# A change to a kernel

A Trainium2 kernel in raw Bass. Each change is traced through the code before it is run; then its result is given, and at the end why.

## The inputs

From the reference program:

~~~python
kernel_name = 'mk_gnn_preln_d4_gnn_r8_113cc4'
~~~

The reference program's inputs, by name, type and shape:

~~~text
x: float32 [12500, 64]
src: int32 [400000]
dst: int32 [400000]
edge_weight: float32 [400000]
L0_gnn_W1: float32 [128, 64]
L0_gnn_b1: float32 [64]
L0_gnn_W2: float32 [64, 64]
L0_gnn_b2: float32 [64]
L1_gnn_W: float32 [64, 64]
L1_gnn_b: float32 [64]
L2_gnn_W1: float32 [128, 64]
L2_gnn_b1: float32 [64]
L2_gnn_W2: float32 [128, 64]
L2_gnn_b2: float32 [64]
L3_gnn_W_self: float32 [64, 64]
L3_gnn_b_self: float32 [64]
L3_gnn_W_neigh: float32 [64, 64]
L3_gnn_b_neigh: float32 [64]
~~~

## The kernel

This version passes the check below.

~~~python
import concourse.bass as bass
from concourse import mybir
from contextlib import ExitStack
N, E, D = 12500, 400000, 64
P = 128
TILES = -(-N // P)
ROWS = P * TILES
LANE = E // P
K = 25
R = 5
BLOCKS = LANE // K
ITERS = BLOCKS // R
HG = 5
HBUF = 5
CHUNK = 25
PIVOTS = LANE // CHUNK
NT = 7
NGROUPS = TILES // NT
ACC_SETS, ACC_PER_SET = 2, 5
FULL = 3.4028234663852886e38
LAST_ROWS = N - (P - 1) * TILES
BEYOND = 2.0 * E
def build(nc, x, src, dst, edge_weight, l0_w1, l0_b1, l0_w2, l0_b2, l1_w, l1_b,
          l2_w1, l2_b1, l2_w2, l2_b2, l3_ws, l3_bs, l3_wn, l3_bn, out):
    f32, bf16, i32 = mybir.dt.float32, mybir.dt.bfloat16, mybir.dt.int32
    ALU, ACT, AX = mybir.AluOpType, mybir.ActivationFunctionType, mybir.AxisListType
    assert N <= ROWS and E == P * LANE and LANE == K * R * ITERS and BLOCKS == R * ITERS
    ctx = ExitStack()
    with ctx:
        def sb(name, shape, dt=f32):
            return ctx.enter_context(nc.sbuf_tensor(name, shape, dt))
        def ps(name, shape):
            return ctx.enter_context(nc.psum_tensor(name, shape, f32))
        sems = {}
        def sem(name):
            if name not in sems:
                sems[name] = ctx.enter_context(nc.semaphore(name))
            return sems[name]
        def dram(name, shape, dt=f32):
            return nc.dram_tensor(name, shape, dt).ap()
        tab_edge_a = dram("tab_edge_a", (ROWS, D))
        tab_edge_b = dram("tab_edge_b", (ROWS, D))
        tab_gcn = dram("tab_gcn", (ROWS, D))
        tab_hop1 = dram("tab_hop1", (ROWS, D))
        tab_hop2 = dram("tab_hop2", (ROWS, D))
        tab_last = dram("tab_last", (ROWS, D))
        edge_rows = dram("edge_rows", (E, D))
        first_rows = dram("first_rows", (E, D))
        accs = [dram(f"acc{k}", (ROWS + P, D)) for k in range(ACC_SETS * ACC_PER_SET)]
        X = sb("X", [P, TILES, D])
        HM = sb("HM", [P, TILES, 2 * D])
        H, M = HM[:, :, 0:D], HM[:, :, D:2 * D]
        dst_f = sb("dst_f", [P, LANE])
        limit = dst_f
        keep = sb("keep", [P, LANE])
        ring = sb("ring", [P, R, K, D])
        fill = sb("fill", [P, R, K, D])
        idx = sb("idx", [P, R, K], i32)
        idx2 = sb("idx2", [P, R, K], i32)
        wblk = sb("wblk", [P, R, K])
        mblk = sb("mblk", [P, 2, K])
        srcf = sb("srcf", [P, K])
        dupc = sb("dupc", [P, K])
        dup1 = sb("dup1", [P, K])
        dup2 = sb("dup2", [P, K])
        dupjunk = sb("dupjunk", [P, 2, 4, P], bf16)
        hT = sb("hT", [P, 2, 512])
        eqw = sb("eqw", [P, 2, 4, P])
        oh_q = sb("oh_q", [P, HBUF, HG, P], bf16)
        oh_r = sb("oh_r", [P, HBUF, HG, TILES], bf16)
        hq, hr, ht = (sb(n, [P, PIVOTS]) for n in ("hq", "hr", "ht"))
        hi = sb("hi", [P, PIVOTS], i32)
        pivot = sb("pivot", [P, PIVOTS])
        ident = sb("ident", [P, P])
        before = sb("before", [P, P])
        earlier = sb("earlier", [P, P])
        iota_i = sb("iota_i", [P, P], i32)
        iota_b = sb("iota_b", [P, P], bf16)
        colp_i = sb("colp_i", [P, 2], i32)
        lane0 = sb("lane0", [P, 1])
        spare = sb("spare", [P, 1])
        ones = sb("ones", [P, TILES])
        w_ab = sb("w_ab", [D, 2 * D])
        w_diag = sb("w_diag", [P, P])
        w_gcn = sb("w_gcn", [D, D])
        w_hop1 = sb("w_hop1", [P, D])
        w_hop2 = sb("w_hop2", [P, D])
        node_f = sb("node_f", [P, TILES + 1])
        node_i = sb("node_i", [P, TILES + 1], i32)
        chunk_f = sb("chunk_f", [P, TILES + 1])
        chunk_i = sb("chunk_i", [P, TILES + 1], i32)
        edge0 = sb("edge0", [P, TILES + 1])
        w_lastT = sb("w_lastT", [D, 2 * D])
        w_last = sb("w_last", [P, D])
        bias = {n: sb("bias_" + n, [P, D]) for n in ("e1", "e2", "gcn", "hop1", "hop2", "last", "last2")}
        stat = {n: sb("stat_" + n, [P, TILES]) for n in
                ("mean", "var", "rstd", "deg", "has", "incl", "nsrc", "ndst", "inv", "tmp")}
        eps = sb("eps", [P, 1])
        start_i = sb("start_i", [P, TILES], i32)
        end_i = sb("end_i", [P, TILES], i32)
        fix_i = sb("fix_i", [P, 1], i32)
        first_i = sb("first_i", [P, 1], i32)
        prev_i = sb("prev_i", [P, 1], i32)
        col = {n: sb("col_" + n, [P, 1]) for n in
               ("first", "prev", "cnt", "cont", "whole", "k", "contL", "offs", "tot")}
        krow = sb("krow", [D, P])
        krowL = sb("krowL", [D, P])
        carryT = sb("carryT", [D, P + 1])
        tail = sb("tail", [P, D])
        fixrow = sb("fixrow", [P, D])
        zero_row = sb("zero_row", [P, D])
        lane_init = sb("lane_init", [P, D])
        tp = [ps(f"tp{k}", [P, 512]) for k in range(2)]
        om = [ps(f"om{k}", [P, 512]) for k in range(2)]
        hist = ps("hist", [P, TILES])
        pa = ps("pa", [P, P])
        pb = ps("pb", [P, P])
        chunks = ring[:, :, :, :].rearrange("p r k f -> p (r k) f")
        lanes = lambda a: a.rearrange("(p c) -> p c", p=P)
        lrows = lambda a: a.rearrange("(p c) f -> p c f", p=P)
        nrows = lambda a: a.rearrange("(p t) f -> p t f", p=P)
        src_l, dst_l, w_l = lanes(src), lanes(dst), lanes(edge_weight)
        flat = lambda a: a.rearrange("p a b -> p (a b)")
        brow = lambda b: b.rearrange("(a n) -> a n", a=1).partition_broadcast(P)
        def wait(e, name, n):
            if not (isinstance(n, int) and n <= 0):
                e.wait_ge(sem(name), n)
        def gate(e):
            e.sem_inc(sem("gate_" + e.engine.name), 1)
        def loop(e, body):
            body(0)
            with e.Fori(1, ITERS) as i:
                body(i)
        class Chain:
            def __init__(self, e, name):
                self.e, self.name, self.n = e, name, 0
            def __call__(self, ins):
                self.n += 1
                ins.then_inc(sem(self.name), 1)
                self.e.wait_ge(sem(self.name), self.n)
            def clear(self):
                self.e.sem_clear(sem(self.name))
                self.n = 0
        def bcast(ap2, n=D):
            return ap2.unsqueeze(2).broadcast_to([P, ap2.shape[1], n])
        def brow3(b, n):
            return b.unsqueeze(1).broadcast_to([P, n, D])
        SUB = [range(a, min(a + 4, NT)) for a in range(0, NT, 4)]
        assert len(SUB) % 2 == 0 and TILES == NT * NGROUPS
        MM = {n: k * NGROUPS * len(SUB) for k, n in enumerate(("ab", "gcn", "hop1", "hop2", "last"))}
        def batches(name, g):
            return [(MM[name] + g * len(SUB) + q, q % 2, [g * NT + t for t in ts]) for q, ts in enumerate(SUB)]
        def mm_tensor(e, name, g, c0, c1, rhs, m):
            kd = c1 - c0
            for n, u, ts in batches(name, g):
                wait(e, "mm_copied", n - 1)
                for k, t in enumerate(ts):
                    last = e.transpose(tp[u][0:kd, k * P:(k + 1) * P], HM[:, t, c0:c1], ident[:, :])
                last.then_inc(sem("mm_turned"), 1)
                wait(e, "mm_copied", n + 1)
                wait(e, "mm_taken", n - 1)
                for k, t in enumerate(ts):
                    last = e.matmul(om[u][:, k * m:(k + 1) * m], hT[0:kd, u, k * P:(k + 1) * P],
                                    rhs, start=True, stop=True)
                last.then_inc(sem("mm_done"), 1)
        def mm_scalar(e, name, g, kd):
            for n, u, ts in batches(name, g):
                wait(e, "mm_turned", n + 1)
                wait(e, "mm_done", n - 1)
                e.activation(hT[0:kd, u, 0:len(ts) * P], tp[u][0:kd, 0:len(ts) * P], ACT.Copy)\
                    .then_inc(sem("mm_copied"), 1)
        def mm_vector(e, name, g, m, take):
            for n, u, ts in batches(name, g):
                wait(e, "mm_done", n + 1)
                take(om[u][:, 0:len(ts) * m].rearrange("p (n m) -> p n m", n=len(ts)), ts[0], len(ts))\
                    .then_inc(sem("mm_taken"), 1)
            e.wait_ge(sem("mm_taken"), n + 1)
        def norm_vector(e, chain, l, g):
            ts = slice(g * NT, (g + 1) * NT)
            xs, h, m = X[:, ts, :], H[:, ts, :], M[:, ts, :]
            mean, var, rstd = (stat[n][:, ts] for n in ("mean", "var", "rstd"))
            chain(e.tensor_reduce(out=mean, in_=xs, op=ALU.add, axis=AX.X))
            chain(e.tensor_scalar(mean, mean, 1.0 / D, None, ALU.mult))
            chain(e.tensor_tensor(h, xs, bcast(mean), ALU.subtract))
            chain(e.tensor_tensor(m, h, h, ALU.mult))
            e.tensor_reduce(out=var, in_=m, op=ALU.add, axis=AX.X).then_inc(sem("var"), 1)
            e.wait_ge(sem("std"), l * NGROUPS + g + 1)
            chain(e.reciprocal(rstd, rstd))
            chain(e.scalar_tensor_tensor(out=h, in0=h, scalar=0.0, in1=bcast(rstd), op0=ALU.max, op1=ALU.mult))
        def norm_scalar(e, l, g):
            ts = slice(g * NT, (g + 1) * NT)
            e.wait_ge(sem("var"), l * NGROUPS + g + 1)
            e.activation(stat["rstd"][:, ts], stat["var"][:, ts], ACT.Sqrt, bias=eps[:, 0:1], scale=1.0 / D)\
                .then_inc(sem("std"), 1)
        def divide(e, chain, val, n):
            q, r, t, ti = hq[:, 0:n], hr[:, 0:n], ht[:, 0:n], hi[:, 0:n]
            chain(e.tensor_scalar(ti, val, 1.0 / TILES, None, ALU.mult))
            chain(e.tensor_copy(q, ti))
            chain(e.scalar_tensor_tensor(out=r, in0=q, scalar=-float(TILES), in1=val, op0=ALU.mult, op1=ALU.add))
            chain(e.tensor_scalar(t, r, 0.0, None, ALU.is_lt))
            chain(e.tensor_tensor(q, q, t, ALU.subtract))
            chain(e.scalar_tensor_tensor(out=r, in0=t, scalar=float(TILES), in1=r, op0=ALU.mult, op1=ALU.add))
            chain(e.tensor_scalar(t, r, float(TILES), None, ALU.is_ge))
            chain(e.tensor_tensor(q, q, t, ALU.add))
            chain(e.scalar_tensor_tensor(out=r, in0=t, scalar=-float(TILES), in1=r, op0=ALU.mult, op1=ALU.add))
        def onehots(e, name, base, groups):
            for g in range(groups):
                k = g % HBUF
                wait(e, name + "_used", base + g - HBUF + 1)
                for c in range(HG):
                    j = g * HG + c
                    e.tensor_scalar(oh_q[:, k, c, :], iota_b[:, :], hq[:, j:j + 1], None, ALU.is_equal)
                    last = e.tensor_scalar(oh_r[:, k, c, :], iota_b[:, 0:TILES], hr[:, j:j + 1], None, ALU.is_equal)
                last.then_inc(sem(name + "_made"), 1)
        def count_tensor(e, name, base, groups, first):
            for g in range(groups):
                k = g % HBUF
                wait(e, name + "_made", base + g + 1)
                for c in range(HG):
                    last = e.matmul(hist[:, :], oh_q[:, k, c, :], oh_r[:, k, c, :],
                                    start=first and g == 0 and c == 0, stop=c == HG - 1,
                                    skip_group_check=True)
                last.then_inc(sem(name + "_used"), 1)
        PGRP = PIVOTS // HG
        def gather_slot(e, l, i, r, table):
            wait(e, f"indexed{r}", i * 16 + (l * 16 * ITERS + 16))
            gate(e)
            for j in range(K):
                e.indirect_dma_start(out=ring[:, r, j, :], out_offset=None, in_=table[:, :],
                                     in_offset=bass.IndirectOffsetOnAxis(ap=idx[:, r, j:j + 1], axis=0))\
                    .then_inc(sem(f"gathered{l}_{r}"), 16)
        def pass_index(e, l, i, r):
            wait(e, f"gathered{l}_{r}", i * (16 * K))
            gate(e)
            wait(e, "scanned", l * BLOCKS if isinstance(i, int) else i * R + (l * BLOCKS + r - R + 2))
            gate(e)
            wait(e, f"stored{r}", i * 16 + l * 16 * ITERS)
            gate(e)
            e.dma_start(idx[:, r, :], src_l[:, bass.ds((i * R + r) * K, K)]).then_inc(sem(f"indexed{r}"), 16)
        def pass_store(e, l, i, r):
            wait(e, "scanned", i * R + (l * BLOCKS + r + 1))
            e.dma_start(lrows(edge_rows)[:, bass.ds((i * R + r) * K, K), :], ring[:, r, :, :])\
                .then_inc(sem(f"stored{r}"), 16)
        def load_masks(e, chain, i, r):
            chain(e.tensor_copy(mblk[:, 0, :], keep[:, bass.ds((i * R + r) * K, K)]))
        def scan_columns(e, chain, buf, b, r, mask, op0, op1, cols, other=None):
            for n, j in enumerate(cols):
                prev = buf[:, r, j - 1, :] if j else buf[:, (r - 1) % R, K - 1, :]
                if isinstance(b, int) and b + j == 0:
                    prev = zero_row[:, :]
                this = buf[:, r, j, :] if other is None else other[:, n * D:(n + 1) * D]
                chain(e.scalar_tensor_tensor(out=buf[:, r, j, :], in0=prev, scalar=mask[:, j:j + 1],
                                             in1=this, op0=op0, op1=op1))
        def sum_pass_vector(e, l):
            chain = Chain(e, "v_loop")
            def body(i):
                for r in range(R):
                    load_masks(e, chain, i, r)
                    wait(e, f"gathered{l}_{r}", i * (16 * K) + 16 * K)
                    scan_columns(e, chain, ring, i * R + r, r, mblk[:, 0, :], ALU.mult, ALU.add, range(K))
                    chain.clear()
                    e.sem_inc(sem("scanned"), 1)
            loop(e, body)
        def fix_tensor(e, l):
            e.wait_ge(sem("tailed"), l + 1)
            e.transpose(pa[0:D, 0:P], tail[:, :], ident[:, :]).then_inc(sem("tail_turned"), 1)
            e.wait_ge(sem("carried"), l + 1)
            e.transpose(pb[:, 0:D], carryT[:, 0:P], ident[0:D, 0:D]).then_inc(sem("carry_turned"), 1)
        def fix_vector(e, chain, l, op0, op1, row, colc):
            e.tensor_copy(tail[:, :], ring[:, R - 1, K - 1, :]).then_inc(sem("tailed"), 1)
            chain(e.memset(M, 0.0))
            e.sem_inc(sem("cleared"), 1)
            e.wait_ge(sem("tail_turned"), l + 1)
            e.tensor_tensor_scan(out=carryT[:, 1:P + 1], data0=row[:, :], data1=pa[0:D, 0:P], initial=0.0,
                                 op0=op0, op1=op1).then_inc(sem("carried"), 1)
            e.wait_ge(sem("carry_turned"), l + 1)
            e.wait_ge(sem("fix_read"), 16 * (l + 1))
            e.scalar_tensor_tensor(out=fixrow[:, :], in0=pb[:, 0:D], scalar=colc[:, 0:1], in1=fixrow[:, :],
                                   op0=op0, op1=op1).then_inc(sem("fix_made"), 1)
        def fix_gpsimd(e, l):
            for r in range(R):
                e.wait_ge(sem(f"stored{r}"), 16 * ITERS * (l + 1))
            e.indirect_dma_start(out=fixrow[:, :], out_offset=None, in_=edge_rows[:, :],
                                 in_offset=bass.IndirectOffsetOnAxis(ap=fix_i[:, 0:1], axis=0))\
                .then_inc(sem("fix_read"), 16)
            e.wait_ge(sem("fix_made"), l + 1)
            e.indirect_dma_start(out=edge_rows[:, :], out_offset=bass.IndirectOffsetOnAxis(ap=fix_i[:, 0:1], axis=0),
                                 in_=fixrow[:, :], in_offset=None).then_inc(sem("fix_written"), 16)
            e.wait_ge(sem("fix_written"), 16 * (l + 1))
            e.wait_ge(sem("cleared"), l + 1)
            for t in range(TILES):
                e.indirect_dma_start(out=M[:, t, :], out_offset=None, in_=edge_rows[:, :],
                                     in_offset=bass.IndirectOffsetOnAxis(ap=end_i[:, t:t + 1], axis=0),
                                     bounds_check=E - 1, oob_is_err=False).then_inc(sem(f"node_rows{t // NT}"), 16)
        def first_rows_gpsimd(e, k, table):
            for t in range(TILES):
                e.indirect_dma_start(out=first_rows[:, :],
                                     out_offset=bass.IndirectOffsetOnAxis(ap=start_i[:, t:t + 1], axis=0),
                                     in_=H[:, t, :], in_offset=None,
                                     bounds_check=E - 1, oob_is_err=False).then_inc(sem(f"placed{k}"), 16)
            e.indirect_dma_start(out=lane_init[:, :], out_offset=None, in_=table[:, :],
                                 in_offset=bass.IndirectOffsetOnAxis(ap=first_i[:, 0:1], axis=0))\
                .then_inc(sem(f"lane_read{k}"), 16)
        def lane_start_sync(e, k):
            e.wait_ge(sem(f"placed{k}"), 16 * TILES)
            e.wait_ge(sem(f"lane_read{k}"), 16)
            e.dma_start(lrows(first_rows)[:, 0, :], lane_init[:, :]).then_inc(sem(f"lane_placed{k}"), 16)
            e.wait_ge(sem(f"lane_placed{k}"), 16)
        def load_fill(e, l, i, r):
            if not isinstance(i, int):
                wait(e, f"filled{l}", i * R + (r - R + 2))
                gate(e)
            e.dma_start(fill[:, r, :, :], lrows(first_rows)[:, bass.ds((i * R + r) * K, K), :])\
                .then_inc(sem(f"first{l}_{r}"), 16)
        MAXQ = [list(range(a, min(a + 8, K))) for a in range(0, K, 8)]
        NQ = len(MAXQ)
        assert NQ % 2 == 0
        def pairs(cols):
            return [cols[a:a + 2] for a in range(0, len(cols), 2)]
        LASTQ = [list(range(a, min(a + 4, K))) for a in range(0, K, 4)]
        NL = len(LASTQ)
        def back(q):
            return next(m for m in range(1, NL + 1) if (q - m if q >= m else q - m + NL) % 2 == q % 2)
        GROUPS = R * K // ACC_PER_SET
        SET_GROUPS = [len(range(s, GROUPS, ACC_SETS)) for s in range(ACC_SETS)]
        def wait_slot_added(e, i, r):
            if not (isinstance(i, int) and i == 0):
                for s in range(ACC_SETS):
                    upto = len(range(s, (r + 1) * K // ACC_PER_SET, ACC_SETS))
                    wait(e, f"added{s}", i * (16 * ACC_PER_SET * SET_GROUPS[s])
                         - 16 * ACC_PER_SET * (SET_GROUPS[s] - upto))
        def acc_buf(g, k):
            t = (ring if g % 2 else fill)[:, :, :, :].rearrange("p r k f -> p (r k) f")
            return t[:, k * NT:(k + 1) * NT, :]
        block = ctx.enter_context(nc.Block())
        def store_table(e, l, table):
            for g in range(NGROUPS):
                ts = slice(g * NT, (g + 1) * NT)
                e.wait_ge(sem("table_made"), (l - 1) * NGROUPS + g + 1)
                e.dma_start(nrows(table)[:, ts, :], H[:, ts, :]).then_inc(sem(f"tab{l}"), 16)
        @block.sync
        def _(e):
            e.dma_start(keep[:, :].bitcast(i32), dst_l).then_inc(sem("dst_in"), 16)
            e.wait_ge(sem("const"), 1)
            e.dma_start(prev_i[1:P, :], dst_l[0:P - 1, LANE - 1:LANE], allow_slow_non_contiguous=True)\
                .then_inc(sem("dst_in"), 16)
            e.wait_ge(sem("x_padded"), 1)
            e.dma_start(X[0:P - 1, :, :], x[0:(P - 1) * TILES, :].rearrange("(p t) f -> p t f", t=TILES))\
                .then_inc(sem("x_in"), 16)
            e.dma_start(X[P - 1:P, 0:LAST_ROWS, :], x[(P - 1) * TILES:N, :].rearrange("(p t) f -> p t f", p=1))\
                .then_inc(sem("x_in"), 16)
            for tile, w in ((w_ab[:, 0:D], l0_w1[0:D, :]), (w_ab[:, D:2 * D], l0_w1[D:2 * D, :]),
                            (w_gcn[:, :], l1_w[:, :]), (w_hop1[:, :], l2_w1[:, :]), (w_hop2[:, :], l2_w2[:, :]),
                            (w_lastT[:, 0:D], l3_ws[:, :]), (w_lastT[:, D:2 * D], l3_wn[:, :]),
                            *((bias[n][:, :], brow(b)) for n, b in (
                                ("e1", l0_b1), ("e2", l0_b2), ("gcn", l1_b), ("hop1", l2_b1), ("hop2", l2_b2),
                                ("last", l3_bs), ("last2", l3_bn)))):
                e.dma_start(tile, w).then_inc(sem("w_in"), 16)
            e.wait_ge(sem("diag_clear"), 1)
            e.dma_start(w_diag[0:D, 0:D], l0_w2[:, :]).then_inc(sem("w_in"), 16)
            e.dma_start(w_diag[D:P, D:P], l0_w2[:, :]).then_inc(sem("w_in"), 16)
            for r in range(R):
                pass_index(e, 0, 0, r)
            for g in range(NGROUPS):
                ts = slice(g * NT, (g + 1) * NT)
                e.wait_ge(sem("ab_made"), g + 1)
                e.dma_start(nrows(tab_edge_b)[:, ts, :], M[:, ts, :]).then_inc(sem("tab0"), 16)
            e.dma_start(nrows(tab_edge_a), H).then_inc(sem("tab_a"), 16)
            lane_start_sync(e, 0)
            e.wait_ge(sem("acc_zeroed"), 16 * len(accs))
            for r in range(R):
                load_fill(e, 0, 0, r)
            with e.Fori(1, ITERS) as i:
                for r in range(R):
                    pass_index(e, 0, i, r)
                    load_fill(e, 0, i, r)
            for l, table in ((1, tab_gcn), (2, tab_hop1), (3, tab_hop2)):
                store_table(e, l, table)
                def body(i):
                    for r in range(R):
                        pass_index(e, l, i, r)
                loop(e, body)
            store_table(e, 4, tab_last)
            lane_start_sync(e, 1)
            def body4(i):
                for r in range(R):
                    wait(e, "messages", (i * R + (r - R + 1)) * NL)
                    gate(e)
                    load_fill(e, 4, i, r)
                    e.dma_start(idx[:, r, :], src_l[:, bass.ds((i * R + r) * K, K)]).then_inc(sem(f"first4_{r}"), 16)
                    e.dma_start(wblk[:, r, :], w_l[:, bass.ds((i * R + r) * K, K)]).then_inc(sem(f"first4_{r}"), 16)
            loop(e, body4)
            for s in range(ACC_SETS):
                e.wait_ge(sem(f"added{s}"), 16 * ACC_PER_SET * SET_GROUPS[s] * ITERS)
            for g in range(NGROUPS):
                ts = slice(g * NT, (g + 1) * NT)
                wait(e, "aggregated", 3 * NGROUPS + g - 1)
                for k, a in enumerate(accs):
                    e.dma_start(acc_buf(g, k), nrows(a[0:ROWS, :])[:, ts, :]).then_inc(sem(f"acc_in{g % 2}"), 16)
            e.wait_ge(sem("x_final"), 1)
            e.dma_start(out[0:(P - 1) * TILES, :].rearrange("(p t) f -> p t f", t=TILES), X[0:P - 1, :, :])\
                .then_inc(sem("x_out"), 16)
            e.dma_start(out[(P - 1) * TILES:N, :].rearrange("(p t) f -> p t f", p=1), X[P - 1:P, 0:LAST_ROWS, :])\
                .then_inc(sem("x_out"), 16)
            e.wait_ge(sem("x_out"), 32)
        @block.gpsimd
        def _(e):
            chain = Chain(e, "g_chain")
            chain(e.memset(ident[:, :], 0.0))
            chain(e.memset(before[:, :], 1.0))
            chain(e.memset(earlier[:, :], 1.0))
            chain(e.affine_select(out=ident[:, :], in_=ident[:, :], compare_op=ALU.not_equal, fill=1.0,
                                  base=0, pattern=[[-1, P]], channel_multiplier=1))
            chain(e.affine_select(out=before[:, :], in_=before[:, :], compare_op=ALU.is_gt, fill=0.0,
                                  base=0, pattern=[[1, P]], channel_multiplier=-1))
            chain(e.affine_select(out=earlier[:, :], in_=earlier[:, :], compare_op=ALU.is_gt, fill=0.0,
                                  base=0, pattern=[[-1, P]], channel_multiplier=1))
            chain(e.iota(iota_i[:, :], pattern=[[1, P]], base=0, channel_multiplier=0))
            chain(e.iota(colp_i[:, 0:1], pattern=[[0, 1]], base=0, channel_multiplier=LANE))
            chain(e.iota(colp_i[:, 1:2], pattern=[[0, 1]], base=ROWS, channel_multiplier=1))
            chain(e.memset(prev_i[:, :], -1))
            chain(e.iota(node_i[:, :], pattern=[[1, TILES + 1]], base=0, channel_multiplier=TILES))
            e.sem_inc(sem("const"), 1)
            e.wait_ge(sem("chunked"), 1)
            for t in range(TILES + 1):
                e.indirect_dma_start(out=chunks[:, t, 0:CHUNK].bitcast(i32), out_offset=None,
                                     in_=dst.rearrange("(c k) -> c k", k=CHUNK),
                                     in_offset=bass.IndirectOffsetOnAxis(ap=chunk_i[:, t:t + 1], axis=0))\
                    .then_inc(sem("chunks_in"), 16)
            e.wait_ge(sem("tab0"), 16 * NGROUPS)
            e.wait_ge(sem("placeable"), 1)
            for r in range(R):
                gather_slot(e, 0, 0, r, tab_edge_b)
            e.wait_ge(sem("tab_a"), 16)
            e.wait_ge(sem("zeroed"), 16 * (LANE // (R * K)))
            first_rows_gpsimd(e, 0, tab_edge_a)
            with e.Fori(1, ITERS) as i:
                for r in range(R):
                    gather_slot(e, 0, i, r, tab_edge_b)
            fix_gpsimd(e, 0)
            for l, table in ((1, tab_gcn), (2, tab_hop1), (3, tab_hop2)):
                e.wait_ge(sem(f"tab{l}"), 16 * NGROUPS)
                def body(i):
                    for r in range(R):
                        gather_slot(e, l, i, r, table)
                loop(e, body)
                fix_gpsimd(e, l)
            e.wait_ge(sem("tab4"), 16 * NGROUPS)
            first_rows_gpsimd(e, 1, tab_last)
            e.wait_ge(sem("acc_zeroed"), 16 * len(accs))
            def body4(i):
                for r in range(R):
                    wait(e, "messages", (i * R + r) * NL + NL)
                    wait(e, "targets", i * R + (r + 1))
                    gate(e)
                    for g in range(K // ACC_PER_SET):
                        G = r * (K // ACC_PER_SET) + g
                        s = G % ACC_SETS
                        n = i * SET_GROUPS[s] + G // ACC_SETS
                        if not (isinstance(n, int) and n == 0):
                            wait(e, f"added{s}", n * (16 * ACC_PER_SET))
                            gate(e)
                        for a in range(ACC_PER_SET):
                            j = g * ACC_PER_SET + a
                            e.indirect_dma_start(
                                out=accs[s * ACC_PER_SET + a][:, :],
                                out_offset=bass.IndirectOffsetOnAxis(ap=idx2[:, r, j:j + 1], axis=0),
                                in_=ring[:, r, j, :], in_offset=None, compute_op=ALU.add)\
                                .then_inc(sem(f"added{s}"), 16)
            loop(e, body4)
        @block.vector
        def _(e):
            chain = Chain(e, "v_chain")
            e.memset(fill[:, :, :, :], 0.0).then_inc(sem("fill_clear"), 1)
            e.memset(X[96:P, :, :], 0.0).then_inc(sem("x_padded"), 1)
            e.memset(w_diag[:, :], 0.0).then_inc(sem("diag_clear"), 1)
            chain(e.memset(zero_row[:, :], 0.0))
            e.wait_ge(sem("const"), 1)
            chain(e.tensor_copy(iota_b[:, :], iota_i[:, :]))
            chain(e.tensor_copy(lane0[:, :], colp_i[:, 0:1]))
            chain(e.tensor_copy(spare[:, :], colp_i[:, 1:2]))
            chain(e.memset(ones[:, :], 1.0))
            chain(e.memset(carryT[:, :], 0.0))
            chain(e.memset(eps[:, :], 1e-5))
            chain(e.tensor_copy(node_f[:, :], node_i[:, :]))
            def take_ab(p, t, n):
                e.tensor_tensor(H[:, t:t + n, :], p[:, :, 0:D], brow3(bias["e1"][:, :], n), ALU.add)
                return e.tensor_copy(M[:, t:t + n, :], p[:, :, D:2 * D])
            e.wait_ge(sem("dst_in"), 32)
            chain(e.tensor_copy(first_i[:, :], keep[:, 0:1].bitcast(i32)))
            chain(e.tensor_copy(dst_f[:, :], keep[:, :].bitcast(i32)))
            chain(e.tensor_copy(col["first"][:, :], first_i[:, :]))
            chain(e.tensor_copy(col["prev"][:, :], prev_i[:, :]))
            chain(e.tensor_tensor(keep[:, 1:LANE], dst_f[:, 1:LANE], dst_f[:, 0:LANE - 1], ALU.is_equal))
            chain(e.memset(keep[:, 0:1], 0.0))
            loop_chain = Chain(e, "v_loop")
            chain(e.tensor_copy(pivot[:, :], dst_f[:, 0:LANE:CHUNK]))
            divide(e, chain, pivot[:, :], PIVOTS)
            onehots(e, "hd", 0, PGRP)
            e.wait_ge(sem("hd_used"), PGRP)
            chain(e.tensor_scalar(oh_q[:, :, :, :].rearrange("p a b c -> p (a b c)")[:, 0:LANE], dst_f[:, :], col["first"][:, 0:1], 0.0, ALU.is_equal, ALU.add,
                                  accum_out=col["cnt"][:, :]))
            chain(e.tensor_scalar(limit[:, :], keep[:, :], 2.0, -1.0, ALU.mult, ALU.add))
            chain(e.tensor_scalar(limit[:, :], limit[:, :], FULL, None, ALU.mult))
            chain(e.scalar_tensor_tensor(out=fix_i[:, :], in0=col["cnt"][:, :], scalar=-1.0, in1=lane0[:, :],
                                         op0=ALU.add, op1=ALU.add))
            chain(e.tensor_tensor(col["cont"][:, :], col["first"][:, :], col["prev"][:, :], ALU.is_equal))
            chain(e.tensor_scalar(col["whole"][:, :], col["cnt"][:, :], float(LANE), None, ALU.is_equal))
            chain(e.tensor_tensor(col["k"][:, :], col["whole"][:, :], col["cont"][:, :], ALU.mult))
            chain(e.tensor_scalar(col["contL"][:, :], col["cont"][:, :], 2.0, -1.0, ALU.mult, ALU.add))
            chain(e.tensor_scalar(col["contL"][:, :], col["contL"][:, :], FULL, None, ALU.mult))
            chain(e.tensor_tensor_scan(out=stat["incl"][:, :], data0=ones[:, :], data1=hist[:, :],
                                       initial=0.0, op0=ALU.mult, op1=ALU.add))
            chain(e.tensor_copy(col["tot"][:, :], stat["incl"][:, TILES - 1:TILES]))
            e.sem_inc(sem("counted"), 1)
            e.wait_ge(sem("offset"), 1)
            chain(e.tensor_copy(col["offs"][:, :], pa[:, 0:1]))
            chain(e.tensor_copy(krow[:, :], pb[0:D, :]))
            chain(e.tensor_scalar(krowL[:, :], krow[:, :], 2.0, -1.0, ALU.mult, ALU.add))
            chain(e.tensor_scalar(krowL[:, :], krowL[:, :], FULL, None, ALU.mult))
            chain(e.tensor_copy(chunk_f[:, 0:1], col["offs"][:, :]))
            chain(e.tensor_scalar(chunk_f[:, 1:TILES + 1], stat["incl"][:, :], col["offs"][:, 0:1], None, ALU.add))
            chain(e.tensor_scalar(chunk_f[:, :], chunk_f[:, :], -1.0, 0.0, ALU.add, ALU.max))
            chain(e.tensor_copy(chunk_i[:, :], chunk_f[:, :]))
            e.sem_inc(sem("chunked"), 1)
            def place_nodes():
                e.wait_ge(sem("chunks_in"), 16 * (TILES + 1))
                mc = chunks[:, 0:TILES + 1, 0:CHUNK]
                chain(e.tensor_tensor(mc, mc.bitcast(i32), bcast(node_f[:, :], CHUNK), ALU.is_lt))
                chain(e.tensor_reduce(out=edge0[:, :], in_=mc, op=ALU.add, axis=AX.X))
                chain(e.scalar_tensor_tensor(out=edge0[:, :], in0=chunk_f[:, :], scalar=float(CHUNK), in1=edge0[:, :],
                                             op0=ALU.mult, op1=ALU.add))
                chain(e.tensor_tensor(stat["deg"][:, :], edge0[:, 1:TILES + 1], edge0[:, 0:TILES], ALU.subtract))
                chain(e.tensor_scalar(stat["has"][:, :], stat["deg"][:, :], 0.0, None, ALU.is_gt))
                chain(e.tensor_scalar(stat["tmp"][:, :], stat["has"][:, :], -BEYOND, BEYOND, ALU.mult, ALU.add))
                chain(e.tensor_tensor(start_i[:, :], stat["tmp"][:, :], edge0[:, 0:TILES], ALU.add))
                chain(e.scalar_tensor_tensor(out=end_i[:, :], in0=stat["tmp"][:, :], scalar=-1.0,
                                             in1=edge0[:, 1:TILES + 1], op0=ALU.add, op1=ALU.add))
                e.sem_inc(sem("placeable"), 1)
                chain(e.tensor_scalar(stat["deg"][:, :], stat["deg"][:, :], 1.0, None, ALU.max))
                chain(e.reciprocal(stat["inv"][:, :], stat["deg"][:, :]))
                e.sem_inc(sem("degrees"), 1)
            e.wait_ge(sem("w_in"), 16 * 16)
            chain(e.tensor_tensor(w_ab[:, 0:D], w_ab[:, 0:D], w_ab[:, D:2 * D], ALU.subtract))
            chain(e.tensor_tensor(bias["last"][:, :], bias["last"][:, :], bias["last2"][:, :], ALU.add))
            e.wait_ge(sem("x_in"), 32)
            for g in range(NGROUPS + 1):
                if g < NGROUPS:
                    norm_vector(e, chain, 0, g)
                    e.sem_inc(sem("normed"), 1)
                if g == NGROUPS - 2:
                    place_nodes()
                if g:
                    mm_vector(e, "ab", g - 1, 2 * D, take_ab)
                    e.sem_inc(sem("ab_made"), 1)
            def body0(i):
                for r in range(R):
                    b = i * R + r
                    load_masks(e, loop_chain, i, r)
                    loop_chain(e.tensor_copy(mblk[:, 1, :], limit[:, bass.ds(b * K, K)]))
                    wait(e, f"first0_{r}", i * 16 + 16)
                    scan_columns(e, loop_chain, fill, b, r, mblk[:, 0, :], ALU.mult, ALU.add, range(K))
                    e.sem_inc(sem("filled0"), 1)
                    wait(e, f"gathered0_{r}", i * (16 * K) + 16 * K)
                    loop_chain(e.tensor_tensor(ring[:, r, :, :], ring[:, r, :, :], fill[:, r, :, :], ALU.add))
                    e.sem_inc(sem("summed0"), 1)
                    loop_chain(e.tensor_copy(srcf[:, :], idx[:, r, :]))
                    divide(e, loop_chain, srcf[:, :], K)
                    onehots(e, "hs", b * (K // HG), K // HG)
                    for q, cols in enumerate(MAXQ):
                        wait(e, "products0", b * NQ + (q + 1))
                        scan_columns(e, loop_chain, ring, b, r, mblk[:, 1, :], ALU.min, ALU.max, cols, om[q % 2])
                        e.sem_inc(sem("taken0"), 1)
                    loop_chain.clear()
                    e.sem_inc(sem("scanned"), 1)
            loop(e, body0)
            fix_vector(e, chain, 0, ALU.min, ALU.max, krowL, col["contL"])
            e.wait_ge(sem("hs_used"), LANE // HG)
            chain(e.tensor_scalar(stat["nsrc"][:, :], hist[:, :], 1.0, None, ALU.max))
            e.sem_inc(sem("degrees"), 1)
            e.wait_ge(sem("rooted"), 2)
            chain(e.reciprocal(stat["nsrc"][:, :], stat["nsrc"][:, :]))
            chain(e.reciprocal(stat["ndst"][:, :], stat["ndst"][:, :]))
            for g in range(NGROUPS):
                ts = slice(g * NT, (g + 1) * NT)
                h, m, xs = H[:, ts, :], M[:, ts, :], X[:, ts, :]
                e.wait_ge(sem(f"node_rows{g}"), 16 * NT)
                chain(e.tensor_tensor(m, m, brow3(bias["e2"][:, :], NT), ALU.add))
                chain(e.tensor_tensor(h, m, m, ALU.subtract))
                chain(e.scalar_tensor_tensor(out=h.bitcast(i32), in0=h, scalar=0.0, in1=bcast(stat["has"][:, ts]),
                                             op0=ALU.is_equal, op1=ALU.mult))
                chain(e.tensor_tensor(m, m, xs, ALU.add))
                chain(e.copy_predicated(xs, h.bitcast(i32), m))
                norm_vector(e, chain, 1, g)
                chain(e.tensor_tensor(h, h, bcast(stat["nsrc"][:, ts]), ALU.mult))
                e.sem_inc(sem("table_made"), 1)
            sum_pass_vector(e, 1)
            def take_gcn(p, t, n):
                h, xs = H[:, t:t + n, :], X[:, t:t + n, :]
                chain(e.tensor_tensor(h, p, brow3(bias["gcn"][:, :], n), ALU.add))
                chain(e.scalar_tensor_tensor(out=h, in0=h, scalar=0.01, in1=h, op0=ALU.mult, op1=ALU.max))
                return e.tensor_tensor(xs, xs, h, ALU.add)
            def take_hop1(p, t, n):
                h = H[:, t:t + n, :]
                chain(e.tensor_tensor(h, p, brow3(bias["hop1"][:, :], n), ALU.add))
                return e.tensor_scalar(h, h, 0.0, None, ALU.max)
            def take_add(name):
                def take(p, t, n):
                    h, xs = H[:, t:t + n, :], X[:, t:t + n, :]
                    chain(e.tensor_tensor(h, p, brow3(bias[name][:, :], n), ALU.add))
                    return e.tensor_tensor(xs, xs, h, ALU.add)
                return take
            def nodes(l, name, factor, take, norm):
                fix_vector(e, chain, l, ALU.mult, ALU.add, krow, col["cont"])
                for g in range(NGROUPS + 1):
                    if g < NGROUPS:
                        ts = slice(g * NT, (g + 1) * NT)
                        e.wait_ge(sem(f"node_rows{g}"), 16 * NT * (l + 1))
                        chain(e.tensor_tensor(M[:, ts, :], M[:, ts, :], bcast(stat[factor][:, ts]), ALU.mult))
                        e.sem_inc(sem("aggregated"), 1)
                    if g:
                        mm_vector(e, name, g - 1, D, take)
                        if norm is not None:
                            norm_vector(e, chain, norm, g - 1)
                        e.sem_inc(sem("table_made"), 1)
            nodes(1, "gcn", "ndst", take_gcn, 2)
            sum_pass_vector(e, 2)
            nodes(2, "hop1", "inv", take_hop1, None)
            sum_pass_vector(e, 3)
            nodes(3, "hop2", "inv", take_add("hop2"), 3)
            e.wait_ge(sem("w_turned"), 1)
            chain(e.tensor_copy(w_last[:, :], pa[:, 0:D]))
            e.sem_inc(sem("w_copied"), 1)
            def body4(i):
                for r in range(R):
                    b = i * R + r
                    load_masks(e, loop_chain, i, r)
                    wait(e, f"first4_{r}", i * 48 + 48)
                    loop_chain(e.tensor_copy(srcf[:, :], idx[:, r, :]))
                    e.sem_inc(sem("numbered"), 1)
                    scan_columns(e, loop_chain, fill, b, r, mblk[:, 0, :], ALU.mult, ALU.add, range(K))
                    e.sem_inc(sem("filled4"), 1)
                    for q, cols in enumerate(LASTQ):
                        g = b * NL + q
                        wait(e, "spread", g + 1)
                        wait(e, "products4", b * NL + (q + 1 - back(q)))
                        wait(e, "matched", b * NL + (q + 1 - back(q)))
                        for k, j in enumerate(cols):
                            row = tp[q % 2][:, k * P:(k + 1) * P]
                            e.tensor_scalar(eqw[:, q % 2, k, :], row, srcf[:, j:j + 1], wblk[:, r, j:j + 1],
                                            ALU.is_equal, ALU.mult)
                            last = e.scalar_tensor_tensor(out=dupjunk[:, q % 2, k, :], in0=row, scalar=srcf[:, j:j + 1],
                                                          in1=earlier[:, :], op0=ALU.is_equal, op1=ALU.mult,
                                                          accum_out=dupc[:, j:j + 1])
                        last.then_inc(sem("matched"), 1)
                    wait(e, "matched", b * NL + NL)
                    loop_chain(e.tensor_scalar(dup1[:, :], dupc[:, :], 0.0, None, ALU.is_gt))
                    loop_chain(e.tensor_scalar(dup2[:, :], srcf[:, :], -1.0, spare[:, 0:1], ALU.mult, ALU.add))
                    loop_chain(e.tensor_tensor(dup2[:, :], dup2[:, :], dup1[:, :], ALU.mult))
                    wait_slot_added(e, i, r)
                    loop_chain(e.tensor_tensor(idx2[:, r, :], dup2[:, :], srcf[:, :], ALU.add))
                    loop_chain.clear()
                    e.sem_inc(sem("targets"), 1)
            loop(e, body4)
            for g in range(NGROUPS + 1):
                if g < NGROUPS:
                    m = M[:, g * NT:(g + 1) * NT, :]
                    e.wait_ge(sem(f"acc_in{g % 2}"), 16 * len(accs) * (g // 2 + 1))
                    chain(e.tensor_tensor(m, acc_buf(g, 0), acc_buf(g, 1), ALU.add))
                    for k in range(2, len(accs)):
                        chain(e.tensor_tensor(m, m, acc_buf(g, k), ALU.add))
                    e.sem_inc(sem("aggregated"), 1)
                if g:
                    mm_vector(e, "last", g - 1, D, take_add("last"))
            e.sem_inc(sem("x_final"), 1)
        @block.scalar
        def _(e):
            zero = fill[:, :, :, :].rearrange("p r k f -> p (r k) f")
            firsts = iter(range(0, LANE, R * K))
            def zero_part(c):
                e.dma_start(lrows(first_rows)[:, c:c + R * K, :], zero).then_inc(sem("zeroed"), 16)
            e.wait_ge(sem("fill_clear"), 1)
            for g in range(NGROUPS + 1):
                if g < NGROUPS:
                    norm_scalar(e, 0, g)
                    if g % 2:
                        zero_part(next(firsts))
                if g:
                    mm_scalar(e, "ab", g - 1, D)
            for c in firsts:
                zero_part(c)
            for a in accs:
                e.dma_start(a.rearrange("(p t) f -> p t f", p=P), zero[:, 0:TILES + 1, :])\
                    .then_inc(sem("acc_zeroed"), 16)
            e.wait_ge(sem("degrees"), 1)
            e.activation(stat["ndst"][:, :], stat["deg"][:, :], ACT.Sqrt).then_inc(sem("rooted"), 1)
            def body0(i):
                for r in range(R):
                    b = i * R + r
                    wait(e, "summed0", b + 1)
                    e.activation(ring[:, r, :, :], ring[:, r, :, :], ACT.Relu).then_inc(sem("relued0"), 1)
                    for q, cols in enumerate(MAXQ):
                        rows, w = (P, len(cols) // 2 * P) if len(cols) > 1 else (D, P)
                        wait(e, "turned0", b * NQ + (q + 1))
                        wait(e, "products0", b * NQ + (q - 1))
                        e.activation(hT[0:rows, q % 2, 0:w], tp[q % 2][0:rows, 0:w], ACT.Copy)\
                            .then_inc(sem("copied0"), 1)
                    pass_store(e, 0, i, r)
            loop(e, body0)
            e.wait_ge(sem("degrees"), 2)
            e.activation(stat["nsrc"][:, :], stat["nsrc"][:, :], ACT.Sqrt).then_inc(sem("rooted"), 1)
            for g in range(NGROUPS):
                norm_scalar(e, 1, g)
            for l, name, kd, norm in ((1, "gcn", D, 2), (2, "hop1", 2 * D, None), (3, "hop2", 2 * D, 3)):
                def body(i):
                    for r in range(R):
                        pass_store(e, l, i, r)
                loop(e, body)
                for g in range(NGROUPS):
                    mm_scalar(e, name, g, kd)
                    if norm is not None:
                        norm_scalar(e, norm, g)
            def body4(i):
                for r in range(R):
                    b = i * R + r
                    wait_slot_added(e, i, r)
                    for q, cols in enumerate(LASTQ):
                        wait(e, "products4", b * NL + (q + 1))
                        e.activation(ring[:, r, cols[0]:cols[-1] + 1, :],
                                     om[q % 2][:, 0:len(cols) * D].rearrange("p (k f) -> p k f", f=D), ACT.Copy)\
                            .then_inc(sem("messages"), 1)
            loop(e, body4)
            for g in range(NGROUPS):
                mm_scalar(e, "last", g, 2 * D)
        @block.tensor
        def _(e):
            e.wait_ge(sem("const"), 1)
            count_tensor(e, "hd", 0, PGRP, True)
            e.wait_ge(sem("counted"), 1)
            e.matmul(pa[:, 0:1], before[:, :], col["tot"][:, :], start=True, stop=True)
            e.matmul(pb[0:D, :], col["k"][:, 0:1].broadcast_to([P, D]), ident[:, :], start=True, stop=True)\
                .then_inc(sem("offset"), 1)
            for g in range(NGROUPS):
                e.wait_ge(sem("normed"), g + 1)
                mm_tensor(e, "ab", g, 0, D, w_ab[:, :], 2 * D)
            e.wait_ge(sem("placeable"), 1)
            def body0(i):
                for r in range(R):
                    b = i * R + r
                    wait(e, "relued0", b + 1)
                    for q, cols in enumerate(MAXQ):
                        wait(e, "copied0", b * NQ + (q - 1))
                        gate(e)
                        for k, c in enumerate(pairs(cols)):
                            m = len(c) * D
                            last = e.transpose(tp[q % 2][0:m, k * P:(k + 1) * P],
                                               ring[:, r, c[0]:c[-1] + 1, :], ident[:, :])
                        last.then_inc(sem("turned0"), 1)
                        wait(e, "copied0", b * NQ + (q + 1))
                        wait(e, "taken0", b * NQ + (q - 1))
                        for k, c in enumerate(pairs(cols)):
                            m = len(c) * D
                            last = e.matmul(om[q % 2][:, k * P:k * P + m], hT[0:m, q % 2, k * P:(k + 1) * P],
                                            w_diag[0:m, 0:m], start=True, stop=True)
                        last.then_inc(sem("products0"), 1)
                    count_tensor(e, "hs", b * (K // HG), K // HG, isinstance(i, int) and r == 0)
            loop(e, body0)
            fix_tensor(e, 0)
            for l, name, c0, rhs in ((1, "gcn", D, w_gcn), (2, "hop1", 0, w_hop1), (3, "hop2", 0, w_hop2)):
                fix_tensor(e, l)
                for g in range(NGROUPS):
                    e.wait_ge(sem("aggregated"), (l - 1) * NGROUPS + g + 1)
                    mm_tensor(e, name, g, c0, 2 * D, rhs[:, :], D)
            e.transpose(pa[:, 0:D], w_lastT[:, :], ident[0:D, 0:D]).then_inc(sem("w_turned"), 1)
            def spread(b, q, cols):
                wait(e, "matched", b * NL + (q + 1 - back(q)))
                for k, j in enumerate(cols):
                    last = e.matmul(tp[q % 2][:, k * P:(k + 1) * P], srcf[:, j:j + 1].broadcast_to([P, P]),
                                    ident[:, :], start=True, stop=True)
                last.then_inc(sem("spread"), 1)
            def body4(i):
                for r in range(R):
                    b = i * R + r
                    wait(e, "numbered", b + 1)
                    spread(b, 0, LASTQ[0])
                    for q, cols in enumerate(LASTQ):
                        if q + 1 < NL:
                            spread(b, q + 1, LASTQ[q + 1])
                        if q == 0:
                            wait(e, "filled4", b + 1)
                        wait(e, "matched", b * NL + (q + 1))
                        wait(e, "messages", b * NL + (q + 1 - back(q)))
                        for k, j in enumerate(cols):
                            last = e.matmul(om[q % 2][:, k * D:(k + 1) * D], eqw[:, q % 2, k, :],
                                            fill[:, r, j, :], start=True, stop=True)
                        last.then_inc(sem("products4"), 1)
            loop(e, body4)
            e.wait_ge(sem("w_copied"), 1)
            for g in range(NGROUPS):
                e.wait_ge(sem("aggregated"), 3 * NGROUPS + g + 1)
                mm_tensor(e, "last", g, 0, 2 * D, w_last[:, :], D)
_INS = ["x", "src", "dst", "edge_weight", "L0_gnn_W1", "L0_gnn_b1", "L0_gnn_W2", "L0_gnn_b2", "L1_gnn_W",
        "L1_gnn_b", "L2_gnn_W1", "L2_gnn_b1", "L2_gnn_W2", "L2_gnn_b2", "L3_gnn_W_self", "L3_gnn_b_self",
        "L3_gnn_W_neigh", "L3_gnn_b_neigh"]
def kernel(**inputs):
    import numpy as _np
    import concourse.bacc as _bacc
    from concourse import mybir as _mybir
    from concourse.bass_utils import run_bass_kernel_spmd as _run
    nc = _bacc.Bacc("TRN2", target_bir_lowering=False, num_devices=1)
    arrays, args = {}, []
    for name in _INS:
        a = _np.ascontiguousarray(inputs[name])
        arrays["in_" + name] = a
        args.append(nc.dram_tensor("in_" + name, a.shape, _mybir.dt.from_np(a.dtype), kind="ExternalInput").ap())
    args.append(nc.dram_tensor("out_0", (N, D), _mybir.dt.float32, kind="ExternalOutput").ap())
    build(nc, *args)
    return _run(nc, [arrays], core_ids=[0]).results[0]["out_0"]
~~~

## The check

Each version is built for the chip and then run in the instruction-level simulator with its race detector on. The run must end, and the outputs must be finite and agree with the reference within bounds. A version can fail by a data race, a semaphore race, a deadlock, NaN or inf, wrong values, a read of memory that it has not written, or a refusal by the build. The simulator fills memory that was never written with NaN and refuses most reads of bytes that still belong to an earlier tile.

## Change 1, to the kernel above

~~~diff
--- before.py
+++ after.py
@@ -253,6 +253,12 @@
                                              in1=this, op0=op0, op1=op1))
         def sum_pass_vector(e, l):
             chain = Chain(e, "v_loop")
+            chain(e.memset(M, 0.0))
+            if l == 2:
+                chain(e.memset(fill[:, :, :, :], 0.0))
+                e.sem_inc(sem("fill_clear"), 1)
+            chain.clear()
+            e.sem_inc(sem("cleared"), 1)
             def body(i):
                 for r in range(R):
                     load_masks(e, chain, i, r)
@@ -268,8 +274,6 @@
             e.transpose(pb[:, 0:D], carryT[:, 0:P], ident[0:D, 0:D]).then_inc(sem("carry_turned"), 1)
         def fix_vector(e, chain, l, op0, op1, row, colc):
             e.tensor_copy(tail[:, :], ring[:, R - 1, K - 1, :]).then_inc(sem("tailed"), 1)
-            chain(e.memset(M, 0.0))
-            e.sem_inc(sem("cleared"), 1)
             e.wait_ge(sem("tail_turned"), l + 1)
             e.tensor_tensor_scan(out=carryT[:, 1:P + 1], data0=row[:, :], data1=pa[0:D, 0:P], initial=0.0,
                                  op0=op0, op1=op1).then_inc(sem("carried"), 1)
@@ -367,7 +371,6 @@
                 e.dma_start(nrows(tab_edge_b)[:, ts, :], M[:, ts, :]).then_inc(sem("tab0"), 16)
             e.dma_start(nrows(tab_edge_a), H).then_inc(sem("tab_a"), 16)
             lane_start_sync(e, 0)
-            e.wait_ge(sem("acc_zeroed"), 16 * len(accs))
             for r in range(R):
                 load_fill(e, 0, 0, r)
             with e.Fori(1, ITERS) as i:
@@ -380,6 +383,13 @@
                     for r in range(R):
                         pass_index(e, l, i, r)
                 loop(e, body)
+                if l == 2:
+                    e.wait_ge(sem("fill_clear"), 2)
+                    for a in accs:
+                        e.dma_start(a.rearrange("(p t) f -> p t f", p=P),
+                                    fill[:, :, :, :].rearrange("p r k f -> p (r k) f")[:, 0:TILES + 1, :])\
+                            .then_inc(sem("acc_zeroed"), 16)
+            e.wait_ge(sem("acc_zeroed"), 16 * len(accs))
             store_table(e, 4, tab_last)
             lane_start_sync(e, 1)
             def body4(i):
@@ -573,6 +583,9 @@
                         e.sem_inc(sem("taken0"), 1)
                     loop_chain.clear()
                     e.sem_inc(sem("scanned"), 1)
+            e.wait_ge(sem("tab0"), 16 * NGROUPS)
+            chain(e.memset(M, 0.0))
+            e.sem_inc(sem("cleared"), 1)
             loop(e, body0)
             fix_vector(e, chain, 0, ALU.min, ALU.max, krowL, col["contL"])
             e.wait_ge(sem("hs_used"), LANE // HG)
@@ -680,18 +693,19 @@
             def zero_part(c):
                 e.dma_start(lrows(first_rows)[:, c:c + R * K, :], zero).then_inc(sem("zeroed"), 16)
             e.wait_ge(sem("fill_clear"), 1)
+            e.wait_ge(sem("x_in"), 32)
+            for _ in range(4):
+                zero_part(next(firsts))
             for g in range(NGROUPS + 1):
                 if g < NGROUPS:
                     norm_scalar(e, 0, g)
-                    if g % 2:
+                    if g < NGROUPS - 2:
                         zero_part(next(firsts))
                 if g:
                     mm_scalar(e, "ab", g - 1, D)
+            e.wait_ge(sem("tab0"), 16 * NGROUPS)
             for c in firsts:
                 zero_part(c)
-            for a in accs:
-                e.dma_start(a.rearrange("(p t) f -> p t f", p=P), zero[:, 0:TILES + 1, :])\
-                    .then_inc(sem("acc_zeroed"), 16)
             e.wait_ge(sem("degrees"), 1)
             e.activation(stat["ndst"][:, :], stat["deg"][:, :], ACT.Sqrt).then_inc(sem("rooted"), 1)
             def body0(i):
~~~

### Trace

Step 1. Hunks, in order.
- `sum_pass_vector`: adds `memset(M)`, for l=2 `memset(fill)` and an increment of `fill_clear`, then `chain.clear()` on `v_loop` and an increment of `cleared`.
- `fix_vector`: loses its `memset(M)` and its `cleared` increment.
- Sync, layer 0: loses the wait `acc_zeroed` >= 160 before `load_fill(e, 0, 0, r)`.
- Sync, l=2: after the index loop, waits `fill_clear` >= 2, sends ten DMAs from `fill` to `accs`, and waits for 160 before `store_table(e, 4, ...)`.
- Vector, before `loop(e, body0)`: waits `tab0` >= 224, clears M, increments `cleared`.
- Scalar: waits `x_in` >= 32, re-spaces the `zero_part` calls, waits `tab0`, loses the acc zeroing.

Step 2. Sizes. TILES=98, NGROUPS=14, NT=7, LANE=3125, ITERS=25 and R*K=125, so `firsts` yields 25 starts. The new calls are 4 before the loop, 12 for g=0..11, and 9 left: 25. `zeroed` reaches 400, equal to gpsimd's `16 * (LANE // (R * K))`. `next(firsts)` never runs dry, having yielded only 16 by then.

Step 3. M clear in sum pass 1. Can any access to M be pending? Layer 0's node section waits `node_rows{g}` >= 112 for g=0..13, so all 98 gathers landed. `norm_vector` reads m for the variance with `then_inc(sem("var"), 1)`, and the following `std` wait covers that read. `store_table(e, 1, ...)` may still be reading H. H is columns 0:64 of each HM row and M is 64:128, so the bytes are disjoint.

Step 4. M clears for passes 2 and 3. PE transposes M in "gcn" (c0=D) and H with M in "hop1". The last `mm_vector` waits `mm_done`, whose matmul follows PE's wait on `mm_copied`, which follows `mm_turned`. Every transpose has therefore completed. Norm's reads are covered as in step 3. Gathers for the prior layer were waited at `16 * NT * (l + 1)`.

Step 5. Layer 0 M clear. The DMAs that read M are the 14 `tab_edge_b` stores, each adding 16 to `tab0`; the new wait asks for exactly 224, so all full increments arrived. The Trainium skill's DMA page says the data is done only at the full count, and that holds here. `tab_a` and `first_rows_gpsimd` read H only. PE's "ab" transposes use 0:D. `body0` never touches M, so the zeros survive until the gathers.

Step 6. Does this interleaved overlap look like a conflict? Exact bytes do not meet. The passing kernel's `pass_store` already puts stores of interleaved column blocks of `edge_rows` in flight under separate semaphores `stored{r}`, whose outer ranges overlap while their bytes do not. That is a DRAM example, so a small doubt about SBUF treatment remains, but no printed line makes it a fault.

Step 7. `cleared`. Values become 1 before body0, then 2, 3, 4 at passes 1, 2, 3. `fix_gpsimd(e, l)` waits l+1. For l=0 it waits 1; the second increment comes only after the vector waits on `node_rows`, which gpsimd issues after that wait. For l=3 it waits 4, which exists. Each increment follows a chained wait on the memset, so gathers into M are ordered after it. Rows dropped by `bounds_check` stay zero.

Step 8. What went with the removed lines in `fix_vector`? `tensor_copy(tail)` increments `tailed`; the scan waits `tail_turned`, which PE gives after reading `tail`. The scan's inputs `row` and `pa` do not depend on the removed memset. `fixrow` is guarded by `fix_read`. Nothing needed the old chain.

Step 9. `v_loop`. `body0` ends every slot with `loop_chain.clear()`, so the semaphore is 0 on entry to pass 1; earlier passes end the same way. Pass 1 goes 1 then 0; pass 2 goes 1, 2, then 0; the Python counter resets as well. Only the vector engine increments, waits and clears it, and each clear follows a satisfied wait. The first body slot starts at n=0, matching.

Step 10. Removed wait before layer 0's `load_fill`. Can fill be overwritten while a zero DMA reads it? Gpsimd waits `zeroed` >= 400 before issuing the scatters; sync's `lane_start_sync(e, 0)` waits `placed0` >= 1568. All 25 reads of fill therefore precede the load. The acc DMAs, formerly the other readers, are no longer there at this time.

Step 11. Fill clear at l=2. Layer 0 loads are all waited through `first0_r`, and fill's vector uses are chained. Nothing in layers 1 to 3 uses fill otherwise. The second memset is chained before `fill_clear` becomes 2. Could sync's wait for 2 pass early? The first increment gives 1 only. Scalar's wait for 1 was met long before, since its zero parts lead to `first0_r`, on which the vector waits.

Step 12. Acc DMAs. Each acc has 12544+128=12672 rows, 99 per partition, and the source `[:, 0:TILES + 1, :]` is 99 of 125 rows, all zeros. Ten DMAs give 160. Sync waits for 160 before `load_fill(e, 4, ...)`, and gpsimd waits for the same before its accumulating scatters. PE and vector writes or reads of fill in body4 come behind `first4_r`. Both source and destination are legal for an SP DMA.

Step 13. Cycles? Scalar's `x_in` depends on sync, which needs `const`, `x_padded` and `dst_in`; none needs scalar. Scalar's later `tab0` wait needs `ab_made`=14, hence `mm_copied` through the last batch: scalar issued all of those inside its loop. Vector's `place_nodes` at g=12 needs `chunks_in`, from gpsimd after `chunked`. Sync before the `ab_made` stores calls `pass_index(e, 0, 0, r)`, whose waits are all zero and skipped. Vector's own `tab0` wait follows its fourteenth `ab_made`. Gpsimd then reaches `zeroed` after scalar's last nine parts; what scalar needs from gpsimd there, such as `chunks_in` through vector's `place_nodes`, gpsimd issues before its wait for `zeroed`.

Step 14. Cycle at l=2? Sync waits `fill_clear` 2 after issuing all indices; the vector increments at the start of that pass, before needing them. Sync's 160 wait depends only on its own DMAs. `store_table(e, 3, ...)` still follows in order. No blocked chain appears.

Step 15. Weighing. No fault was found in bytes, counts or order. The riskiest new access is the layer 0 clear of M beside DMA reads of M and H; `e.wait_ge(sem("tab0"), 16 * NGROUPS)` closes the M part, and column separation closes the H part. The lost acc wait is closed by `placed0` behind `zeroed`. The forecast is a pass.

Verdict before the run: it passes the check (chance of passing: 90 in 100).

### Result

The version passed the check.

## Why change 1 passed

A near version failed with a data race:

~~~text
RaceCondition: Single-core race (core 0)
WRITE(HM) without proper synchronization with prior op READ(HM) that updates tab0 to 16, but this WRITE only waited on tab0 >= 0. The prior op is SDMA packets on HWDGE queue of SP (qSPDynamicHW) engines 0,1,2,3,4,5,6,7,8,9,10,11,12,13,14,15 (#25 on engine 0).
Prior Instruction I-96 :  SP DMACopy wait:S[ab_made]>=1 out=[dt.float32@tab_edge_b_set:[[6272, 128], [64, 7], [1, 64]]] in=[dt.float32@HM_set+64:[[12544, 128], [128, 7], [1, 64]]] queue=qSPDynamicHW mode=Copy oob_is_err=True cce_op=AluOpType.bypass single_packet=False ant_dge_precooked=True  update:S[tab0]+=16
[cut]
~~~

From that version to this one:

~~~diff
--- before.py
+++ after.py
@@ -584,4 +584,5 @@
                     loop_chain.clear()
                     e.sem_inc(sem("scanned"), 1)
+            e.wait_ge(sem("tab0"), 16 * NGROUPS)
             chain(e.memset(M, 0.0))
             e.sem_inc(sem("cleared"), 1)
~~~

The easiest place to break was the layer 0 clear of M, moved ahead of `loop(e, body0)`. Sync's fourteen stores `e.dma_start(nrows(tab_edge_b)[:, ts, :], M[:, ts, :])` read M and each adds 16 to `tab0`. Vector's `ab_made` increments let them start but say nothing of their end.

The near version lacks only vector's `e.wait_ge(sem("tab0"), 16 * NGROUPS)`. Its message names such a store, with `S[ab_made]>=1`, as a prior READ(HM), and a WRITE that "only waited on tab0 >= 0". The write is not printed; it is likely `chain(e.memset(M, 0.0))`. Scalar's own `tab0` wait does not hold vector back.

Here vector waits for 14 * 16 = 224, all the stores' increments, before it writes. The rule is in the message, and the Trainium skill's page "DMA: Bandwidth & Descriptors" says that only the full count shows a DMA complete.

In the original kernel the clear stood in `fix_vector`, after `body0`. There vector had waited on `gathered0_{r}`, and gpsimd issued those gathers only after `e.wait_ge(sem("tab0"), 16 * NGROUPS)`.

The trace in hindsight. The forecast was right. Step 5 decided it: it set 14 stores of 16 against a wait for exactly 224, and step 15 named this clear as the riskiest access.

Step 13 has one false detail: "which needs `const`, `x_padded` and `dst_in`". Before the X loads sync waits only for `const` and `x_padded`; `dst_in` is raised by sync's own DMAs and waited on by vector. The conclusion that no cycle arises is unchanged.

The other counts hold on recount: 4 + 12 + 9 = 25 zero parts giving 400, 98 * 16 = 1568, and `cleared` rising to 4.

The pass settles step 6's doubt for this checker: clearing M while the store of the interleaved H may be in flight raised no race. Behaviour on a chip was not run.

To carry over. When a clear of a buffer moves earlier past work that carried its ordering, list the DMAs that still read the buffer and check that the clearing engine itself, directly or through a chain of waits, is ordered after their full semaphore count.
